# A change to a kernel

A Trainium2 kernel in Tile. Each change is traced through the code before it is run; then its result is given, and at the end why.

## The inputs

From the reference program:

~~~python
kernel_name = 'mk_gnn_ffn_d1_gnn_r8_d2da37'
~~~

The reference program's inputs, by name, type and shape:

~~~text
x: float32 [6250, 256]
src: int32 [200000]
dst: int32 [200000]
L0_gnn_W1: float32 [256, 256]
L0_gnn_b1: float32 [256]
L0_gnn_W2: float32 [256, 256]
L0_gnn_b2: float32 [256]
L0_gnn_W3: float32 [256, 256]
L0_gnn_b3: float32 [256]
L0_ffn_attention_mask: float32 [8, 1, 1, 512]
L0_ffn_wr: float32 [256, 1]
L0_ffn_br: float32 [1]
L0_ffn_w1: float32 [256, 1024]
L0_ffn_b1: float32 [1024]
L0_ffn_w2: float32 [1024, 256]
L0_ffn_b2: float32 [256]
~~~

## The kernel

This version passes the check below.

~~~python
from contextlib import ExitStack
import concourse.bass as bass
import concourse.tile as tile
from concourse import mybir
from concourse.bass import ds
from concourse._compat import with_exitstack
FP = mybir.dt.float32
BF = mybir.dt.bfloat16
I32 = mybir.dt.int32
U16 = mybir.dt.uint16
AF = mybir.ActivationFunctionType
OP = mybir.AluOpType
PSUM = bass.MemoryType.PSUM
DRAM = bass.MemoryType.DRAM
P = 128
N = 6250
D = 256
KD = D // P
E = 200000
H = 1024
KH = H // P
NT = (N + P - 1) // P
NP = NT * P
LAST = N - (NT - 1) * P
EPS = 1e-5
EC = (E + P - 1) // P
ELAST = E - (P - 1) * EC
GC = 2
GE = GC * P
NG = (E - NT) // GE + NT
NCH = NG * GC
NSLOT = NCH * P
LAG = 2
TOP = 3124
TC = (TOP + P - 1) // P
FAR = float(1 << 26)
LOWEST = -3.4028234663852886e38
@with_exitstack
def tile_gcn_then_mixture_of_depths_ffn(
    ctx: ExitStack,
    tc: tile.TileContext,
    x: bass.AP,
    src: bass.AP,
    dst: bass.AP,
    w_g: list,
    b_g: list,
    wr: bass.AP,
    br: bass.AP,
    w1: bass.AP,
    b1: bass.AP,
    w2: bass.AP,
    b2: bass.AP,
    out: bass.AP,
):
    nc = tc.nc
    consts = ctx.enter_context(tc.tile_pool(name="consts", bufs=1))
    big = ctx.enter_context(tc.tile_pool(name="big", bufs=1))
    dram = ctx.enter_context(tc.tile_pool(name="dram", bufs=1, space=DRAM))
    work = ctx.enter_context(tc.tile_pool(name="work", bufs=3))
    small = ctx.enter_context(tc.tile_pool(name="small", bufs=4))
    ps_a = ctx.enter_context(tc.tile_pool(name="ps_a", bufs=3, space=PSUM))
    ps_t = ctx.enter_context(tc.tile_pool(name="ps_t", bufs=2, space=PSUM))
    ps_m = ctx.enter_context(tc.tile_pool(name="ps_m", bufs=2, space=PSUM))
    ps_1 = ctx.enter_context(tc.tile_pool(name="ps_1", bufs=1, space=PSUM))
    slots = dram.tile([NSLOT, 2], I32, name="slots")
    table = dram.tile([NP, D], FP, name="table")
    rows = dram.tile([NP, 2 * D], FP, name="rows")
    picks = dram.tile([TC * P, 2], I32, name="picks")
    iota_i = consts.tile([P, P], I32, name="iota_i")
    nc.gpsimd.iota(iota_i, pattern=[[1, P]], base=0, channel_multiplier=0)
    diff_i = consts.tile([P, P], I32, name="diff_i")
    nc.gpsimd.iota(diff_i, pattern=[[1, P]], base=0, channel_multiplier=-1)
    part_i = consts.tile([P, 1], I32, name="part_i")
    nc.gpsimd.iota(part_i, pattern=[[0, 1]], base=0, channel_multiplier=1)
    group_i = consts.tile([P, NG], I32, name="group_i")
    nc.gpsimd.iota(group_i, pattern=[[1, NG]], base=0, channel_multiplier=0)
    node_i = consts.tile([P, NT], I32, name="node_i")
    nc.gpsimd.iota(node_i, pattern=[[P, NT]], base=0, channel_multiplier=1)
    iota = consts.tile([P, P], FP, name="iota")
    nc.vector.tensor_copy(iota, iota_i)
    iota_b = consts.tile([P, P], BF, name="iota_b")
    nc.vector.tensor_copy(iota_b, iota_i)
    ident = consts.tile([P, P], FP, name="ident")
    nc.vector.tensor_scalar(ident, diff_i, 0.0, None, op0=OP.is_equal)
    above = consts.tile([P, P], FP, name="above")
    nc.vector.tensor_scalar(above, diff_i, 0.0, None, op0=OP.is_gt)
    upto = consts.tile([P, P], FP, name="upto")
    nc.vector.tensor_scalar(upto, diff_i, 0.0, None, op0=OP.is_ge)
    before = consts.tile([P, P], FP, name="before")
    nc.vector.tensor_scalar(before, diff_i, 0.0, None, op0=OP.is_lt)
    ones = consts.tile([P, P], FP, name="ones")
    nc.vector.memset(ones, 1.0)
    h = big.tile([P, NT, D], FP, name="h")
    wg_sb = []
    bg_sb = []
    sort = ExitStack()
    sp = sort.enter_context(tc.tile_pool(name="sort", bufs=1))
    sp2 = sort.enter_context(tc.tile_pool(name="sort2", bufs=2))
    dst_i = sp.tile([P, EC], I32, name="dst_i")
    src_i = sp.tile([P, EC], I32, name="src_i")
    nc.vector.memset(dst_i[96:, ELAST:], NP)
    nc.vector.memset(src_i[96:, ELAST:], 0)
    for t_sb, t_in in ((dst_i, dst), (src_i, src)):
        nc.sync.dma_start(t_sb[: P - 1, :], t_in[: (P - 1) * EC].rearrange("(p c) -> p c", c=EC))
        nc.sync.dma_start(t_sb[P - 1 :, :ELAST], t_in[(P - 1) * EC :].rearrange("(p c) -> p c", p=1))
    nc.vector.memset(h[96:, NT - 1, :], 0.0)
    for a in range(0, NT - 1, 12):
        nc.scalar.dma_start(h[:, a : a + 12, :], x[a * P : (a + 12) * P, :].rearrange("(t p) d -> p t d", p=P))
    nc.scalar.dma_start(h[:LAST, NT - 1, :], x[(NT - 1) * P :, :])
    for i in range(3):
        w_sb = consts.tile([P, KD, D], FP, name=f"wg{i}")
        nc.sync.dma_start(w_sb, w_g[i].rearrange("(k p) f -> p k f", p=P))
        wg_sb.append(w_sb)
        b_sb = consts.tile([P, D], FP, name=f"bg{i}")
        nc.sync.dma_start(b_sb, b_g[i][None, :].to_broadcast([P, D]))
        bg_sb.append(b_sb)
    t_i = sp.tile([P, EC], I32, name="t_i")
    nc.vector.tensor_scalar(t_i, dst_i, 7, None, op0=OP.logical_shift_right)
    pair = sp.tile([P, EC, 2], I32, name="pair")
    nc.vector.tensor_copy(pair[:, :, 0], src_i)
    nc.vector.tensor_scalar(pair[:, :, 1], dst_i, P - 1, None, op0=OP.bitwise_and)
    t_b = sp.tile([P, EC], BF, name="t_b")
    nc.vector.tensor_copy(t_b, t_i)
    lo_b = sp.tile([P, EC], BF, name="lo_b")
    nc.vector.tensor_copy(lo_b, pair[:, :, 1])
    ones_e = sp.tile([P, EC], BF, name="ones_e")
    nc.vector.memset(ones_e, 1.0)
    fill = sp.tile([P, NCH, 2], I32, name="fill")
    nc.gpsimd.memset(fill, -1)
    nc.gpsimd.tensor_copy(fill[:, :, 0], part_i.to_broadcast([P, NCH]))
    nc.sync.dma_start(slots.rearrange("(p k) two -> p (k two)", p=P), fill.rearrange("p k two -> p (k two)"))
    mine = sp.tile([P, NT], FP, name="mine")
    for t in range(NT):
        m = sp2.tile([P, EC], BF, name="mask")
        nc.vector.tensor_scalar(m, t_b, float(t), None, op0=OP.is_equal, op1=OP.add, accum_out=mine[:, t : t + 1])
    ps_pre = ps_m.tile([P, NT], FP, name="ps_m")
    nc.tensor.matmul(ps_pre, above, mine, start=True, stop=True)
    pre = sp.tile([P, NT], FP, name="pre")
    nc.vector.tensor_copy(pre, ps_pre)
    ps_cnt = ps_m.tile([P, NT], FP, name="ps_m")
    nc.tensor.matmul(ps_cnt, ones, mine, start=True, stop=True)
    ng_i = sp.tile([P, NT], I32, name="ng_i")
    nc.vector.tensor_scalar(ng_i, ps_cnt, float(GE - 1), None, op0=OP.add)
    nc.vector.tensor_scalar(ng_i, ng_i, GE.bit_length() - 1, None, op0=OP.logical_shift_right)
    ng = sp.tile([P, NT], FP, name="ng")
    nc.vector.tensor_copy(ng, ng_i)
    gend = sp.tile([P, NT], FP, name="gend")
    nc.vector.tensor_tensor_scan(gend, ones[:, :NT], ng, 0.0, op0=OP.mult, op1=OP.add)
    first = sp.tile([P, NT], FP, name="first")
    nc.vector.tensor_sub(first, gend, ng)
    nc.vector.scalar_tensor_tensor(first, first, float(GE), pre, op0=OP.mult, op1=OP.add)
    nc.vector.tensor_scalar(first, first, -1.0, None, op0=OP.add)
    ps_col = ps_m.tile([P, 1], FP, name="ps_m")
    nc.tensor.matmul(ps_col[:NT, :], mine, ones[:, :1], start=True, stop=True)
    col_i = sp.tile([P, 1], I32, name="col_i")
    nc.vector.tensor_scalar(col_i[:NT, :], ps_col[:NT, :], float(GE - 1), None, op0=OP.add)
    nc.vector.tensor_scalar(col_i[:NT, :], col_i[:NT, :], GE.bit_length() - 1, None, op0=OP.logical_shift_right)
    col = sp.tile([P, 1], FP, name="col")
    nc.vector.tensor_copy(col[:NT, :], col_i[:NT, :])
    ps_end = ps_m.tile([P, 1], FP, name="ps_m")
    nc.tensor.matmul(ps_end[:NT, :], upto[:NT, :NT], col[:NT, :], start=True, stop=True)
    end_c = sp.tile([P, 1], FP, name="end_c")
    nc.vector.tensor_copy(end_c[:NT, :], ps_end[:NT, :])
    ended = sp.tile([P, NG], FP, name="ended")
    nc.vector.tensor_scalar(ended[:NT, :], group_i[:NT, :], end_c[:NT, :], None, op0=OP.is_ge)
    tile_of = consts.tile([P, NG], I32, name="tile_of")
    for a in range(0, NG, 512):
        b = min(NG, a + 512)
        ps_of = ps_m.tile([P, 512], FP, name="ps_m")
        nc.tensor.matmul(ps_of[:1, : b - a], ones[:NT, :1], ended[:NT, a:b], start=True, stop=True)
        nc.vector.tensor_scalar(tile_of[:1, a:b], ps_of[:1, : b - a], float(NT - 1), None, op0=OP.min)
    place = sp.tile([P, EC], FP, name="place")
    nc.vector.memset(place, FAR)
    for t in range(NT):
        m = sp2.tile([P, EC], BF, name="mask")
        nc.vector.tensor_scalar(m, t_b, float(t), None, op0=OP.is_equal)
        run = sp2.tile([P, EC], FP, name="run")
        nc.vector.tensor_tensor_scan(run, ones_e, m, first[:, t : t + 1], op0=OP.mult, op1=OP.add)
        nc.vector.copy_predicated(place, m.bitcast(U16), run)
    nc.vector.tensor_copy(t_i, place)
    nc.vector.tensor_scalar(dst_i, t_i, P - 1, None, op0=OP.bitwise_and)
    nc.vector.tensor_scalar(t_i, t_i, 7, None, op0=OP.logical_shift_right)
    nc.vector.scalar_tensor_tensor(dst_i, dst_i, float(NCH), t_i, op0=OP.mult, op1=OP.add)
    for c in range(EC):
        s = nc.gpsimd.indirect_dma_start(
            out=slots,
            out_offset=bass.IndirectOffsetOnAxis(ap=dst_i[:, c : c + 1], axis=0),
            in_=pair[:, c, :],
            in_offset=None,
            bounds_check=NSLOT - 1,
            oob_is_err=False,
        )
        tc.declare_no_dep(s.ins, group="slots", reason="each edge has a row of its own")
        tc.add_to_no_dep_group("slots", s.ins)
    ps_deg = ps_1.tile([P, NT], FP, name="ps_1")
    BC = 16
    for a in range(0, EC, BC):
        n = min(BC, EC - a)
        oh_lo = sp2.tile([P, BC, P], BF, name="oh_lo")
        oh_t = sp2.tile([P, BC, NT], BF, name="oh_t")
        nc.vector.tensor_tensor(
            oh_lo[:, :n],
            lo_b[:, a : a + n, None].to_broadcast([P, n, P]),
            iota_b[:, None, :].to_broadcast([P, n, P]),
            op=OP.is_equal,
        )
        nc.vector.tensor_tensor(
            oh_t[:, :n],
            t_b[:, a : a + n, None].to_broadcast([P, n, NT]),
            iota_b[:, None, :NT].to_broadcast([P, n, NT]),
            op=OP.is_equal,
        )
        for j in range(n):
            nc.tensor.matmul(ps_deg, oh_lo[:, j, :], oh_t[:, j, :], start=(a + j == 0), stop=(a + j == EC - 1))
    def rsqrt(r, v, n):
        nc.scalar.activation(r, v, AF.Sqrt)
        nc.vector.reciprocal(r, r)
        e = small.tile([P, NT], FP, name="newton")[:, :n]
        nc.vector.tensor_mul(e, r, r)
        nc.vector.tensor_mul(e, e, v)
        nc.vector.tensor_scalar(e, e, -0.5, 1.5, op0=OP.mult, op1=OP.add)
        nc.vector.tensor_mul(r, r, e)
    deg = consts.tile([P, NT], FP, name="deg")
    nc.vector.tensor_scalar(deg, ps_deg, 1.0, None, op0=OP.add)
    dinv = consts.tile([P, NT], FP, name="dinv")
    rsqrt(dinv, deg, NT)
    def stats(mv, rstd):
        for t in range(NT):
            st = small.tile([P, 6], FP, name="bn")
            nc.vector.bn_stats(st, h[:, t, :])
            nc.vector.bn_aggr(mv[:, t, :], st)
        var = small.tile([P, NT], FP, name="var")
        nc.vector.tensor_scalar(var, mv[:, :, 1], EPS, None, op0=OP.add)
        rsqrt(rstd, var, NT)
    mv1 = consts.tile([P, NT, 2], FP, name="mv1")
    rstd1 = consts.tile([P, NT], FP, name="rstd1")
    stats(mv1, rstd1)
    sort.close()
    graph = ExitStack()
    gp = graph.enter_context(tc.tile_pool(name="graph", bufs=1))
    gp8 = graph.enter_context(tc.tile_pool(name="graph8", bufs=8))
    slot = gp.tile([P, NCH, 2], I32, name="slot")
    nc.sync.dma_start(slot.rearrange("p k two -> p (k two)"), slots.rearrange("(p k) two -> p (k two)", p=P))
    local = gp.tile([P, NCH], FP, name="local")
    nc.vector.tensor_copy(local, slot[:, :, 1])
    def to_columns(z, name):
        pt = ps_t.tile([P, KD, P], FP, name="ps_t")
        for k in range(KD):
            nc.tensor.transpose(pt[:, k, :], z[:, k * P : (k + 1) * P], ident)
        zt = work.tile([P, KD, P], FP, name=name)
        nc.scalar.activation(zt, pt, AF.Copy)
        return zt
    for layer in range(3):
        for t in range(NT):
            z = work.tile([P, D], FP, name="z")
            if layer == 0:
                nc.vector.tensor_scalar(
                    z, h[:, t, :], mv1[:, t, 0:1], rstd1[:, t : t + 1], op0=OP.subtract, op1=OP.mult
                )
            else:
                nc.vector.scalar_tensor_tensor(
                    z, h[:, t, :], dinv[:, t : t + 1], bg_sb[layer - 1], op0=OP.mult, op1=OP.add
                )
                nc.vector.tensor_relu(z, z)
            zt = to_columns(z, "zt")
            pm = ps_m.tile([P, D], FP, name="ps_m")
            for k in range(KD):
                nc.tensor.matmul(pm, zt[:, k, :], wg_sb[layer][:, k, :], start=(k == 0), stop=(k == KD - 1))
            nc.scalar.activation(h[:, t, :], pm, AF.Copy, scale=dinv[:, t : t + 1])
            nc.sync.dma_start(table[t * P : (t + 1) * P, :], h[:, t, :])
        with tc.manual_schedule(engines={mybir.EngineType.DVE}):
            sums = {}
            for g in range(NG + LAG):
                if g < NG:
                    msg = gp8.tile([P, GC, D], FP, name="msg")
                    for j in range(GC):
                        nc.gpsimd.indirect_dma_start(
                            out=msg[:, j, :],
                            out_offset=None,
                            in_=table,
                            in_offset=bass.IndirectOffsetOnAxis(ap=slot[:, g * GC + j, 0:1], axis=0),
                        )
                    sel = gp8.tile([P, GC, P], FP, name="sel")
                    nc.vector.tensor_tensor(
                        sel,
                        iota[:, None, :].to_broadcast([P, GC, P]),
                        local[:, g * GC : (g + 1) * GC, None].to_broadcast([P, GC, P]),
                        op=OP.is_equal,
                    )
                    pa = ps_a.tile([P, D], FP, name="ps_a")
                    for j in range(GC):
                        nc.tensor.matmul(pa, sel[:, j, :], msg[:, j, :], start=(j == 0), stop=(j == GC - 1))
                    sums[g] = pa
                if g >= LAG:
                    t = nc.vector.value_load(tile_of[:1, g - LAG : g - LAG + 1], min_val=0, max_val=NT - 1)
                    nc.vector.tensor_add(h[:, ds(t, 1), :], h[:, ds(t, 1), :], sums.pop(g - LAG)[:, None, :])
    graph.close()
    ffn = ctx.enter_context(tc.tile_pool(name="ffn", bufs=1))
    ffn4 = ctx.enter_context(tc.tile_pool(name="ffn4", bufs=4))
    ranks = ExitStack()
    rk = ranks.enter_context(tc.tile_pool(name="ranks", bufs=1))
    rk2 = ranks.enter_context(tc.tile_pool(name="ranks2", bufs=2))
    w1_sb = ffn.tile([P, KD, H], FP, name="w1_sb")
    nc.scalar.dma_start(w1_sb, w1.rearrange("(k p) f -> p k f", p=P))
    w2_sb = ffn.tile([P, KH, D], FP, name="w2_sb")
    nc.scalar.dma_start(w2_sb, w2.rearrange("(k p) f -> p k f", p=P))
    b1_sb = ffn.tile([P, KH], FP, name="b1_sb")
    with nc.allow_non_contiguous_dma(reason="a small bias, by partition"):
        nc.scalar.dma_start(b1_sb, b1.rearrange("(k p) -> p k", p=P))
    b2_sb = ffn.tile([P, D], FP, name="b2_sb")
    nc.scalar.dma_start(b2_sb, b2[None, :].to_broadcast([P, D]))
    wr_sb = ffn.tile([P, D], FP, name="wr_sb")
    nc.scalar.dma_start(wr_sb, wr.rearrange("d o -> o d").to_broadcast([P, D]))
    br_sb = ffn.tile([P, 1], FP, name="br_sb")
    nc.scalar.dma_start(br_sb, br[None, :].to_broadcast([P, 1]))
    for t in range(NT):
        n = P if t < NT - 1 else LAST
        xt = ffn4.tile([P, D], FP, name="xt")
        if n < P:
            nc.vector.memset(xt[96:, :], 0.0)
        nc.sync.dma_start(xt[:n, :], x[t * P : t * P + n, :])
        nc.vector.scalar_tensor_tensor(
            h[:, t, :], h[:, t, :], dinv[:, t : t + 1], bg_sb[2], op0=OP.mult, op1=OP.add
        )
        nc.vector.tensor_add(h[:, t, :], h[:, t, :], xt)
    mv2 = ffn.tile([P, NT, 2], FP, name="mv2")
    rstd2 = ffn.tile([P, NT], FP, name="rstd2")
    stats(mv2, rstd2)
    weight = ffn.tile([P, NT], FP, name="weight")
    for t in range(NT):
        n = P if t < NT - 1 else LAST
        ys = ffn4.tile([P, 2, D], FP, name="ys")
        nc.vector.tensor_scalar(
            ys[:, 0, :], h[:, t, :], mv2[:, t, 0:1], rstd2[:, t : t + 1], op0=OP.subtract, op1=OP.mult
        )
        junk = rk2.tile([P, D], FP, name="junk")
        nc.vector.scalar_tensor_tensor(
            junk, ys[:, 0, :], 1.0, wr_sb, op0=OP.mult, op1=OP.mult, accum_out=weight[:, t : t + 1]
        )
        nc.gpsimd.tensor_add(ys[:, 1, :], h[:, t, :], ys[:, 0, :])
        nc.sync.dma_start(rows[t * P : (t + 1) * P, :], ys.rearrange("p s d -> p (s d)"))
        nc.scalar.dma_start(out[t * P : t * P + n, :], ys[:n, 1, :])
    nc.vector.tensor_scalar(weight, weight, br_sb, None, op0=OP.add)
    real = ffn.tile([P, NT], I32, name="real")
    nc.vector.tensor_scalar(real, node_i, float(N), None, op0=OP.is_lt)
    key = ffn.tile([P, NT], FP, name="key")
    nc.vector.memset(key, LOWEST)
    nc.vector.copy_predicated(key, real, weight)
    line = rk.tile([P, NT, P], FP, name="line")
    for a in range(0, NT, 4):
        n = min(4, NT - a)
        pl = ps_t.tile([P, 4, P], FP, name="ps_t")
        for j in range(n):
            nc.tensor.transpose(pl[:, j, :], key[:, a + j : a + j + 1].to_broadcast([P, P]), ident)
        nc.scalar.activation(line[:, a : a + n, :], pl[:, :n, :], AF.Copy)
    higher = ffn.tile([P, 3, NT], FP, name="higher")
    nc.vector.memset(higher[:, 0, :1], 0.0)
    line2 = line.rearrange("p t j -> p (t j)")
    for t in range(NT):
        at = key[:, t : t + 1]
        over = rk2.tile([P, NP], BF, name="over")
        if t:
            nc.vector.tensor_scalar(
                over[:, : t * P], line2[:, : t * P], at, None,
                op0=OP.is_ge, op1=OP.add, accum_out=higher[:, 0, t : t + 1],
            )
        nc.vector.tensor_scalar(
            over[:, t * P :], line2[:, t * P :], at, None,
            op0=OP.is_gt, op1=OP.add, accum_out=higher[:, 1, t : t + 1],
        )
        same = rk2.tile([P, P], FP, name="same")
        nc.vector.scalar_tensor_tensor(
            same, line[:, t, :], at, before, op0=OP.is_equal, op1=OP.mult, accum_out=higher[:, 2, t : t + 1]
        )
    rank = ffn.tile([P, NT], FP, name="rank")
    nc.vector.tensor_add(rank, higher[:, 0, :], higher[:, 1, :])
    nc.vector.tensor_add(rank, rank, higher[:, 2, :])
    late = ffn.tile([P, NT], FP, name="late")
    nc.vector.tensor_scalar(late, rank, float(TOP), FAR, op0=OP.is_ge, op1=OP.mult)
    nc.vector.tensor_add(late, late, rank)
    rank_i = ffn.tile([P, NT], I32, name="rank_i")
    nc.vector.tensor_copy(rank_i, late)
    where = ffn.tile([P, NT], I32, name="where")
    nc.vector.tensor_scalar(where, rank_i, P - 1, None, op0=OP.bitwise_and)
    nc.vector.tensor_scalar(rank_i, rank_i, 7, None, op0=OP.logical_shift_right)
    nc.vector.scalar_tensor_tensor(where, where, float(TC), rank_i, op0=OP.mult, op1=OP.add)
    chosen = ffn.tile([P, NT, 2], I32, name="chosen")
    nc.vector.tensor_copy(chosen[:, :, 0], node_i)
    nc.vector.tensor_copy(chosen[:, :, 1].bitcast(FP), weight)
    none = ffn.tile([P, TC, 2], I32, name="none")
    nc.gpsimd.memset(none, 0)
    nc.gpsimd.memset(none[:, :, 0], N)
    nc.sync.dma_start(picks.rearrange("(p k) two -> p (k two)", p=P), none.rearrange("p k two -> p (k two)"))
    for t in range(NT):
        s = nc.gpsimd.indirect_dma_start(
            out=picks,
            out_offset=bass.IndirectOffsetOnAxis(ap=where[:, t : t + 1], axis=0),
            in_=chosen[:, t, :],
            in_offset=None,
            bounds_check=TC * P - 1,
            oob_is_err=False,
        )
        tc.declare_no_dep(s.ins, group="picks", reason="each rank has a row of its own")
        tc.add_to_no_dep_group("picks", s.ins)
    pick = ffn.tile([P, TC, 2], I32, name="pick")
    nc.sync.dma_start(pick.rearrange("p k two -> p (k two)"), picks.rearrange("(p k) two -> p (k two)", p=P))
    ranks.close()
    ffn2 = ctx.enter_context(tc.tile_pool(name="ffn2", bufs=2))
    for a in range(0, TC, 4):
        n = min(4, TC - a)
        got = []
        yt = ffn2.tile([P, KD, 4 * P], FP, name="yt")
        for j in range(n):
            ysg = ffn4.tile([P, 2, D], FP, name="ysg", bufs=8)
            nc.gpsimd.indirect_dma_start(
                out=ysg.rearrange("p s d -> p (s d)"),
                out_offset=None,
                in_=rows,
                in_offset=bass.IndirectOffsetOnAxis(ap=pick[:, a + j, 0:1], axis=0),
            )
            got.append(ysg)
            pt = ps_t.tile([P, KD, P], FP, name="ps_t")
            for k in range(KD):
                nc.tensor.transpose(pt[:, k, :], ysg[:, 0, k * P : (k + 1) * P], ident)
            nc.vector.tensor_copy(yt[:, :, j * P : (j + 1) * P], pt)
        ht = ffn2.tile([P, KH, 4 * P], FP, name="ht")
        for f in range(KH):
            ph = ps_m.tile([P, 4 * P], FP, name="ps_m")
            for k in range(KD):
                nc.tensor.matmul(
                    ph[:, : n * P], w1_sb[:, k, f * P : (f + 1) * P], yt[:, k, : n * P],
                    start=(k == 0), stop=(k == KD - 1),
                )
            nc.scalar.activation(ht[:, f, : n * P], ph[:, : n * P], AF.Gelu_apprx_tanh, bias=b1_sb[:, f : f + 1])
        for j in range(n):
            po = ps_a.tile([P, D], FP, name="ps_a")
            for f in range(KH):
                nc.tensor.matmul(
                    po, ht[:, f, j * P : (j + 1) * P], w2_sb[:, f, :], start=(f == 0), stop=(f == KH - 1)
                )
            o = ffn4.tile([P, D], FP, name="o")
            nc.vector.tensor_add(o, po, b2_sb)
            nc.vector.scalar_tensor_tensor(
                o, o, pick[:, a + j, 1:2].bitcast(FP), got[j][:, 1, :], op0=OP.mult, op1=OP.add
            )
            s = nc.gpsimd.indirect_dma_start(
                out=out,
                out_offset=bass.IndirectOffsetOnAxis(ap=pick[:, a + j, 0:1], axis=0),
                in_=o,
                in_offset=None,
                bounds_check=N - 1,
                oob_is_err=False,
            )
            tc.declare_no_dep(s.ins, group="out", reason="each chosen node is another row")
            tc.add_to_no_dep_group("out", s.ins)
_G = ["L0_gnn_W1", "L0_gnn_W2", "L0_gnn_W3", "L0_gnn_b1", "L0_gnn_b2", "L0_gnn_b3"]
_F = ["L0_ffn_wr", "L0_ffn_br", "L0_ffn_w1", "L0_ffn_b1", "L0_ffn_w2", "L0_ffn_b2"]
def kernel(**inputs):
    import numpy as np
    import concourse.bacc as bacc
    from concourse.bass_utils import run_bass_kernel_spmd
    nc = bacc.Bacc("TRN2", target_bir_lowering=False, num_devices=1)
    arrays, aps = {}, {}
    for name in ["x", "src", "dst"] + _G + _F:
        a = np.ascontiguousarray(inputs[name])
        arrays[f"in_{name}"] = a
        aps[name] = nc.dram_tensor(f"in_{name}", a.shape, mybir.dt.from_np(a.dtype), kind="ExternalInput").ap()
    out = nc.dram_tensor("out_0", (N, D), FP, kind="ExternalOutput").ap()
    g = [aps[n] for n in _G]
    with tile.TileContext(nc) as tc:
        tile_gcn_then_mixture_of_depths_ffn(
            tc, aps["x"], aps["src"], aps["dst"], g[:3], g[3:], *(aps[n] for n in _F), out
        )
    r = run_bass_kernel_spmd(nc, [arrays], core_ids=[0])
    return r.results[0]["out_0"]
~~~

## The check

Each version is built for the chip and then run in the instruction-level simulator with its race detector on. The run must end, and the outputs must be finite and agree with the reference within bounds. A version can fail by a data race, a semaphore race, a deadlock, NaN or inf, wrong values, a read of memory that it has not written, or a refusal by the build. The simulator fills memory that was never written with NaN and refuses most reads of bytes that still belong to an earlier tile. Tile gives a tile its slot at its first write; tiles of one tag take their slots in the order in which the code first writes them, while other ready work may be reordered; a deadlock over slots is found when the kernel is built.

## Change 1, to the kernel above

~~~diff
--- before.py
+++ after.py
@@ -1,14 +1,18 @@
 from contextlib import ExitStack
+from math import ceil, sqrt
 import concourse.bass as bass
 import concourse.tile as tile
 from concourse import mybir
 from concourse.bass import ds
 from concourse._compat import with_exitstack
 FP = mybir.dt.float32
+FR = mybir.dt.float32r
+F16 = mybir.dt.float16
 BF = mybir.dt.bfloat16
 I32 = mybir.dt.int32
 U16 = mybir.dt.uint16
 AF = mybir.ActivationFunctionType
+AX = mybir.AxisListType
 OP = mybir.AluOpType
 PSUM = bass.MemoryType.PSUM
 DRAM = bass.MemoryType.DRAM
@@ -23,6 +27,518 @@
 NP = NT * P
 LAST = N - (NT - 1) * P
 EPS = 1e-5
+TOP = 3124
+TC = (TOP + P - 1) // P
+FAR = float(1 << 26)
+LOWEST = -3.4028234663852886e38
+NOWHERE = 1 << 20
+EXACT = 2048
+RC = 400
+RN = E // RC
+K = 8
+WMAX = 4
+PIECE = 7
+BANK = 512
+def chunks_of(a, b):
+    n = E * (sqrt(min(b, N) / N) - sqrt(min(a, N) / N))
+    return max(1, ceil((n + 5 * sqrt(n)) / P))
+def windows():
+    banks = []
+    for t in range(NT):
+        n = P if t < NT - 1 else LAST
+        best = None
+        for width in (4, 3, 2):
+            made = []
+            for d in range(0, n, width):
+                w = min(width, n - d)
+                a = t * P + d
+                made.append((a, w, chunks_of(a, a + w)))
+            cost = sum(c * (P + NT * width) for _, _, c in made)
+            if best is None or cost < best[0]:
+                best = (cost, width, made)
+        _, width, made = best
+        per = BANK // (NT * width)
+        banks.append([made[i : i + per] for i in range(0, len(made), per)])
+    return banks
+BANKS = windows()
+SLOTS = [(a, w, c) for t in BANKS for bank in t for a, w, n in bank for c in range(n)]
+SC = ceil(len(SLOTS) / P)
+WIDTH = [w for _, w, _ in SLOTS]
+MOST = [max(n for bank in t for _, _, n in bank) for t in BANKS]
+GROUPS = [(0, 1), (1, 6), (6, SC)]
+@with_exitstack
+def by_counts(
+    ctx: ExitStack,
+    tc: tile.TileContext,
+    x: bass.AP,
+    src: bass.AP,
+    dst: bass.AP,
+    plan: bass.AP,
+    w_g: list,
+    b_g: list,
+    wr: bass.AP,
+    br: bass.AP,
+    w1: bass.AP,
+    b1: bass.AP,
+    w2: bass.AP,
+    b2: bass.AP,
+    out: bass.AP,
+    flag: bass.AP,
+):
+    nc = tc.nc
+    keep = ctx.enter_context(tc.tile_pool(name="keep", bufs=1))
+    dram = ctx.enter_context(tc.tile_pool(name="c_dram", bufs=1, space=DRAM))
+    work = ctx.enter_context(tc.tile_pool(name="c_work", bufs=2))
+    small = ctx.enter_context(tc.tile_pool(name="c_small", bufs=4))
+    ps_t = ctx.enter_context(tc.tile_pool(name="c_ps_t", bufs=2, space=PSUM))
+    ps_m = ctx.enter_context(tc.tile_pool(name="c_ps_m", bufs=2, space=PSUM))
+    rows = dram.tile([NP, 2 * D], FP, name="c_rows")
+    picks = dram.tile([TC * P, 2], I32, name="c_picks")
+    counts = dram.tile([NT, P, NT * P], F16, name="counts")
+    ends = {}
+    for name, t_in, past in (("dst", dst, NOWHERE), ("src", src, 0)):
+        ends[name] = dram.tile([E + P, 1], I32, name=f"{name}_p")
+    diff_i = keep.tile([P, P], I32, name="c_diff_i")
+    nc.gpsimd.iota(diff_i, pattern=[[1, P]], base=0, channel_multiplier=-1)
+    node_i = keep.tile([P, NT], I32, name="c_node_i")
+    nc.gpsimd.iota(node_i, pattern=[[P, NT]], base=0, channel_multiplier=1)
+    ident = keep.tile([P, P], FP, name="c_ident")
+    nc.vector.tensor_scalar(ident, diff_i, 0.0, None, op0=OP.is_equal)
+    ident_h = keep.tile([P, P], F16, name="c_ident_h")
+    nc.vector.tensor_copy(ident_h, ident)
+    before = keep.tile([P, P], FP, name="c_before")
+    nc.vector.tensor_scalar(before, diff_i, 0.0, None, op0=OP.is_lt)
+    ones = keep.tile([P, P], FP, name="c_ones")
+    nc.vector.memset(ones, 1.0)
+    wg_sb = []
+    bg_sb = []
+    for i in range(3):
+        w_sb = keep.tile([P, KD, D], FP, name=f"c_wg{i}")
+        nc.scalar.dma_start(w_sb, w_g[i].rearrange("(k p) f -> p k f", p=P))
+        wg_sb.append(w_sb)
+        b_sb = keep.tile([P, D], FP, name=f"c_bg{i}")
+        nc.scalar.dma_start(b_sb, b_g[i][None, :].to_broadcast([P, D]))
+        bg_sb.append(b_sb)
+    deg = keep.tile([P, NT], FP, name="c_deg")
+    dinv = keep.tile([P, NT], FP, name="c_dinv")
+    bad = keep.tile([P, 3], FP, name="bad")
+    nc.vector.memset(bad, 0.0)
+    def rsqrt(r, v, n):
+        nc.scalar.activation(r, v, AF.Sqrt)
+        nc.vector.reciprocal(r, r)
+        e = small.tile([P, NT], FP, name="c_newton")[:, :n]
+        nc.vector.tensor_mul(e, r, r)
+        nc.vector.tensor_mul(e, e, v)
+        nc.vector.tensor_scalar(e, e, -0.5, 1.5, op0=OP.mult, op1=OP.add)
+        nc.vector.tensor_mul(r, r, e)
+    def to_columns(z, name, func):
+        pt = ps_t.tile([P, KD, P], FP, name="c_pt")
+        for k in range(KD):
+            nc.tensor.transpose(pt[:, k, :], z[:, k * P : (k + 1) * P], ident)
+        zt = work.tile([P, KD, P], FP, name=name)
+        nc.scalar.activation(zt, pt, func)
+        return zt
+    def times(zt, w_sb):
+        pm = ps_m.tile([P, D], FP, name="c_pm")
+        for k in range(KD):
+            nc.tensor.matmul(pm, zt[:, k, :], w_sb[:, k, :], start=(k == 0), stop=(k == KD - 1))
+        return pm
+    gnn = ExitStack()
+    gnn1 = gnn.enter_context(tc.tile_pool(name="gnn1", bufs=1))
+    hl = gnn1.tile([P, NT, 2, D], FR, name="hl")
+    build = ExitStack()
+    b1p = build.enter_context(tc.tile_pool(name="b1p", bufs=1))
+    b2p = build.enter_context(tc.tile_pool(name="b2p", bufs=2))
+    b4p = build.enter_context(tc.tile_pool(name="b4p", bufs=4))
+    ps_b = build.enter_context(tc.tile_pool(name="ps_b", bufs=3, space=PSUM))
+    for name, t_in, past in (("dst", dst, NOWHERE), ("src", src, 0)):
+        p_end = small.tile([P, 1], I32, name=f"past_{name}")
+        nc.vector.memset(p_end, past)
+        nc.sync.dma_start(ends[name][E:, :], p_end)
+        nc.sync.dma_start(ends[name][:E, 0].rearrange("(a b) -> a b", a=16), t_in.rearrange("(a b) -> a b", a=16))
+    dst_rows = dst.rearrange("(r c) -> r c", c=RC)
+    head_i = b1p.tile([1, RN], I32, name="head_i")
+    with nc.allow_non_contiguous_dma(reason="the first of each row"):
+        nc.sync.dma_start(head_i, dst_rows[:, 0:1].rearrange("r one -> one r"))
+    plan_sb = b1p.tile([P, 4, SC], FP, name="plan_sb")
+    nc.sync.dma_start(plan_sb, plan)
+    head_f = b1p.tile([1, RN], FP, name="head_f")
+    nc.vector.tensor_copy(head_f, head_i)
+    ps_h = ps_b.tile([P, RN], FP, name="ps_b")
+    nc.tensor.matmul(ps_h, ones[:1, :], head_f, start=True, stop=True)
+    heads = b1p.tile([P, RN], FP, name="heads")
+    nc.scalar.activation(heads, ps_h, AF.Copy)
+    def first_edge(node, n, name):
+        c1 = b1p.tile([P, n], FP, name=f"c1_{name}")
+        for c in range(n):
+            junk = b2p.tile([P, RN], BF, name="junk_h")
+            nc.vector.tensor_scalar(
+                junk, heads, node[:, c : c + 1], None, op0=OP.is_lt, op1=OP.add, accum_out=c1[:, c : c + 1]
+            )
+        nc.vector.tensor_scalar(c1, c1, -1.0, 0.0, op0=OP.add, op1=OP.max)
+        r_i = b1p.tile([P, n], I32, name=f"ri_{name}")
+        nc.vector.tensor_copy(r_i, c1)
+        c2 = b1p.tile([P, n], FP, name=f"c2_{name}")
+        for c in range(n):
+            row = b4p.tile([P, RC], I32, name="row")
+            nc.gpsimd.indirect_dma_start(
+                out=row, out_offset=None, in_=dst_rows,
+                in_offset=bass.IndirectOffsetOnAxis(ap=r_i[:, c : c + 1], axis=0),
+            )
+            junk = b2p.tile([P, RC], BF, name="junk_r")
+            nc.vector.tensor_scalar(
+                junk, row.bitcast(U16)[:, ::2], node[:, c : c + 1], None,
+                op0=OP.is_lt, op1=OP.add, accum_out=c2[:, c : c + 1],
+            )
+        nc.vector.scalar_tensor_tensor(c2, c1, float(RC), c2, op0=OP.mult, op1=OP.add)
+        return c2
+    codes = b1p.tile([P, 2, SC * P], F16, name="codes")
+    found = b1p.tile([P, SC], FP, name="found")
+    for a, b in GROUPS:
+        n = b - a
+        start = first_edge(plan_sb[:, 0, a:b], n, f"s{a}")
+        nc.vector.tensor_add(start, start, plan_sb[:, 1, a:b])
+        nc.vector.tensor_scalar(start, start, float(E), None, op0=OP.min)
+        at = b1p.tile([P, n], I32, name=f"at{a}")
+        nc.vector.tensor_copy(at, start)
+        for c in range(n):
+            got = {}
+            for name in ("dst", "src"):
+                got[name] = b4p.tile([P, P], I32, name=f"got_{name}")
+                nc.gpsimd.indirect_dma_start(
+                    out=got[name], out_offset=None, in_=ends[name],
+                    in_offset=bass.IndirectOffsetOnAxis(ap=at[:, c : c + 1], axis=0),
+                )
+            width = plan_sb[:, 2, a + c : a + c + 1]
+            hi_i = b2p.tile([P, P], I32, name="hi_i")
+            nc.vector.tensor_scalar(hi_i, got["src"], 7, None, op0=OP.logical_shift_right)
+            lo_i = b2p.tile([P, P], I32, name="lo_i")
+            nc.vector.tensor_scalar(lo_i, got["src"], P - 1, None, op0=OP.bitwise_and)
+            both = b2p.tile([P, 2, P], FP, name="both")
+            nc.vector.tensor_copy(both[:, 1, :], lo_i)
+            j1 = b2p.tile([P, P], FP, name="j1")
+            nc.vector.tensor_scalar(j1, got["dst"], plan_sb[:, 0, a + c : a + c + 1], 1.0, op0=OP.subtract, op1=OP.add)
+            code = b2p.tile([P, P], FP, name="code")
+            nc.vector.scalar_tensor_tensor(code, hi_i, width, j1, op0=OP.mult, op1=OP.add)
+            mask = b2p.tile([P, P], FP, name="mask")
+            nc.vector.tensor_scalar(
+                mask, j1, width, None, op0=OP.is_le, op1=OP.add, accum_out=found[:, a + c : a + c + 1]
+            )
+            nc.vector.tensor_mul(both[:, 0, :], code, mask)
+            pt = ps_t.tile([P, 2, P], FP, name="c_pt")
+            for k in range(2):
+                nc.tensor.transpose(pt[:, k, :], both[:, k, :], ident)
+            nc.scalar.activation(codes[:, :, (a + c) * P : (a + c + 1) * P], pt, AF.Copy)
+    nc.vector.tensor_reduce(bad[:, 2:3], found, axis=AX.X, op=OP.add)
+    up_i = b1p.tile([P, P], I32, name="up_i")
+    nc.gpsimd.iota(up_i, pattern=[[1, P]], base=0, channel_multiplier=0)
+    up_w = b1p.tile([P, NT * WMAX, K], F16, name="up_w")
+    up_l = b1p.tile([P, P, K], F16, name="up_l")
+    nc.gpsimd.iota(up_w, pattern=[[1, NT * WMAX], [0, K]], base=1, channel_multiplier=0, allow_small_or_imprecise_dtypes=True)
+    nc.gpsimd.iota(up_l, pattern=[[1, P], [0, K]], base=0, channel_multiplier=0, allow_small_or_imprecise_dtypes=True)
+    s = 0
+    hot_w = hot_l = None
+    for t in range(NT):
+        strip = b2p.tile([P, NT, P], F16, name="strip")
+        for bank in BANKS[t]:
+            pb = ps_b.tile([P, 512], FP, name="ps_b")
+            at = 0
+            for node, width, chunks in bank:
+                for c in range(chunks):
+                    k = s % K
+                    if k == 0:
+                        wide = NT * max(WIDTH[s : s + K])
+                        hot_w = b2p.tile([P, NT * WMAX, K], F16, name="hot_w")
+                        nc.vector.tensor_tensor(
+                            hot_w[:, :wide, :], up_w[:, :wide, :],
+                            codes[:, 0, None, s : s + K].to_broadcast([P, wide, K]), op=OP.is_equal,
+                        )
+                        hot_l = b2p.tile([P, P, K], F16, name="hot_l")
+                        nc.vector.tensor_tensor(
+                            hot_l, up_l, codes[:, 1, None, s : s + K].to_broadcast([P, P, K]), op=OP.is_equal
+                        )
+                    nc.tensor.matmul(
+                        pb[:, at : at + NT * width], hot_l[:, :, k], hot_w[:, : NT * width, k],
+                        start=(c == 0), stop=(c == chunks - 1),
+                    )
+                    s += 1
+                at += NT * width
+            at = 0
+            i = 0
+            while i < len(bank):
+                node, width, _ = bank[i]
+                n = sum(1 for w in bank[i:] if w[1] == width)
+                d0 = node - t * P
+                nc.scalar.activation(
+                    strip[:, :, d0 : d0 + n * width].rearrange("p h (a j) -> p a h j", j=width),
+                    pb[:, at : at + n * NT * width].rearrange("p (a h j) -> p a h j", a=n, j=width),
+                    AF.Copy,
+                )
+                at += n * NT * width
+                i += n
+        if MOST[t] * P >= EXACT:
+            top = small.tile([P, 1], FP, name="top")
+            nc.vector.tensor_reduce(top, strip, axis=AX.XY, op=OP.max)
+            nc.vector.tensor_scalar(top, top, float(EXACT), None, op0=OP.is_ge)
+            nc.vector.tensor_add(bad[:, 1:2], bad[:, 1:2], top)
+        nc.vector.tensor_add(strip[:, t, :], strip[:, t, :], ident_h)
+        nc.sync.dma_start(counts[t], strip.rearrange("p h d -> p (h d)"))
+    node_f = b1p.tile([P, NT], FP, name="node_f")
+    nc.vector.tensor_scalar(node_f, node_i, 1.0, None, op0=OP.add)
+    upto = b1p.tile([P, NT + 1], FP, name="upto")
+    nc.vector.memset(upto[:, 0:1], 0.0)
+    nc.vector.tensor_copy(upto[:, 1:], first_edge(node_f, NT, "d"))
+    up1 = b1p.tile([P, P], FP, name="up1")
+    nc.vector.tensor_scalar(up1, diff_i, 1.0, None, op0=OP.is_equal)
+    last = b1p.tile([P, P], FP, name="last")
+    nc.vector.tensor_scalar(last, diff_i, float(1 - P), None, op0=OP.is_equal)
+    ps_d = ps_b.tile([P, NT], FP, name="ps_b")
+    nc.tensor.matmul(ps_d, up1, upto[:, 1:], start=True, stop=False)
+    nc.tensor.matmul(ps_d, last, upto[:, :NT], start=False, stop=True)
+    nc.vector.tensor_sub(deg, upto[:, 1:], ps_d)
+    nc.vector.tensor_scalar(deg, deg, 1.0, 1.0, op0=OP.add, op1=OP.max)
+    rsqrt(dinv, deg, NT)
+    SR = RN // 4
+    downs = b1p.tile([SR, 4], FP, name="downs")
+    for i in range(4):
+        here = b4p.tile([P, RC], I32, name="row")[:SR, :]
+        then = b4p.tile([P, RC], I32, name="row")[:SR, :]
+        a = i * SR * RC
+        nc.scalar.dma_start(here, dst[a : a + SR * RC].rearrange("(p c) -> p c", p=SR))
+        nc.scalar.dma_start(then, ends["dst"][a + 1 : a + SR * RC + 1, 0].rearrange("(p c) -> p c", p=SR))
+        down = b2p.tile([P, RC], BF, name="junk_r")[:SR, :]
+        nc.vector.tensor_tensor(down, here, then, op=OP.is_gt)
+        nc.vector.tensor_reduce(downs[:, i : i + 1], down, axis=AX.X, op=OP.add)
+    nc.vector.tensor_reduce(bad[:SR, 0:1], downs, axis=AX.X, op=OP.add)
+    for t in range(NT):
+        n = P if t < NT - 1 else LAST
+        xt = b4p.tile([P, D], FP, name="c_xt")
+        if n < P:
+            nc.vector.memset(xt[96:, :], 0.0)
+        nc.scalar.dma_start(xt[:n, :], x[t * P : t * P + n, :])
+        st = small.tile([P, 6], FP, name="c_bn")
+        nc.vector.bn_stats(st, xt)
+        mv = small.tile([P, 2], FP, name="c_mv")
+        nc.vector.bn_aggr(mv, st)
+        rstd = small.tile([P, 1], FP, name="c_rstd")
+        var = small.tile([P, 1], FP, name="c_var")
+        nc.vector.tensor_scalar(var, mv[:, 1:2], EPS, None, op0=OP.add)
+        rsqrt(rstd, var, 1)
+        z = work.tile([P, D], FP, name="c_z")
+        nc.vector.tensor_scalar(z, xt, mv[:, 0:1], rstd, op0=OP.subtract, op1=OP.mult)
+        pm = times(to_columns(z, "c_zt", AF.Copy), wg_sb[0])
+        nc.scalar.activation(hl[:, t, 0, :], pm, AF.Copy, scale=dinv[:, t : t + 1])
+        nc.vector.scalar_tensor_tensor(
+            hl[:, t, 1, :], pm, dinv[:, t : t + 1], hl[:, t, 0, :].bitcast(FP), op0=OP.mult, op1=OP.subtract
+        )
+    build.close()
+    lay = ExitStack()
+    hp = ctx.enter_context(tc.tile_pool(name="hp", bufs=1, side="right"))
+    h = hp.tile([P, NT, D], FP, name="c_h")
+    l2p = lay.enter_context(tc.tile_pool(name="l2p", bufs=2))
+    l4p = lay.enter_context(tc.tile_pool(name="l4p", bufs=4))
+    ps_a = lay.enter_context(tc.tile_pool(name="c_ps_a", bufs=3, space=PSUM))
+    for layer in range(3):
+        if layer:
+            for t in range(NT):
+                nc.scalar.activation(hl[:, t, 0, :], h[:, t, :], AF.Copy)
+                nc.vector.tensor_sub(hl[:, t, 1, :], h[:, t, :], hl[:, t, 0, :].bitcast(FP))
+        for t in range(NT):
+            strip = l2p.tile([P, NT, P], F16, name="strip_in")
+            nc.sync.dma_start(strip.rearrange("p h d -> p (h d)"), counts[t])
+            pa = ps_a.tile([P, 2 * D], FP, name="c_pa")
+            for i in range(NT // PIECE):
+                piece = l4p.tile([P, PIECE, P], FR, name="piece")
+                if i % 2:
+                    nc.scalar.activation(piece, strip[:, i * PIECE : (i + 1) * PIECE, :], AF.Copy)
+                else:
+                    nc.vector.tensor_copy(piece, strip[:, i * PIECE : (i + 1) * PIECE, :])
+                for j in range(PIECE):
+                    q = i * PIECE + j
+                    nc.tensor.matmul(
+                        pa, piece[:, j, :], hl[:, q].rearrange("p two d -> p (two d)"), start=(q == 0), stop=(q == NT - 1)
+                    )
+            z = work.tile([P, D], FP, name="c_z")
+            nc.vector.scalar_tensor_tensor(
+                z, pa[:, :D], dinv[:, t : t + 1], bg_sb[layer], op0=OP.mult, op1=OP.add
+            )
+            if layer < 2:
+                nc.vector.scalar_tensor_tensor(z, pa[:, D:], dinv[:, t : t + 1], z, op0=OP.mult, op1=OP.add)
+                pm = times(to_columns(z, "c_zt", AF.Relu), wg_sb[layer + 1])
+                nc.scalar.activation(h[:, t, :], pm, AF.Copy, scale=dinv[:, t : t + 1])
+            else:
+                n = P if t < NT - 1 else LAST
+                xt = l2p.tile([P, D], FP, name="c_xt2")
+                if n < P:
+                    nc.vector.memset(xt[96:, :], 0.0)
+                nc.scalar.dma_start(xt[:n, :], x[t * P : t * P + n, :])
+                nc.vector.scalar_tensor_tensor(z, pa[:, D:], dinv[:, t : t + 1], z, op0=OP.mult, op1=OP.add)
+                nc.vector.tensor_add(h[:, t, :], z, xt)
+    lay.close()
+    gnn.close()
+    ps_o = ctx.enter_context(tc.tile_pool(name="c_ps_o", bufs=3, space=PSUM))
+    ffn = ctx.enter_context(tc.tile_pool(name="c_ffn", bufs=1))
+    ffn4 = ctx.enter_context(tc.tile_pool(name="c_ffn4", bufs=4))
+    ranks = ExitStack()
+    rk = ranks.enter_context(tc.tile_pool(name="c_ranks", bufs=1))
+    rk2 = ranks.enter_context(tc.tile_pool(name="c_ranks2", bufs=2))
+    w1_sb = ffn.tile([P, KD, H], FP, name="w1_sb")
+    nc.scalar.dma_start(w1_sb, w1.rearrange("(k p) f -> p k f", p=P))
+    w2_sb = ffn.tile([P, KH, D], FP, name="w2_sb")
+    nc.scalar.dma_start(w2_sb, w2.rearrange("(k p) f -> p k f", p=P))
+    b1_sb = ffn.tile([P, KH], FP, name="b1_sb")
+    with nc.allow_non_contiguous_dma(reason="a small bias, by partition"):
+        nc.scalar.dma_start(b1_sb, b1.rearrange("(k p) -> p k", p=P))
+    b2_sb = ffn.tile([P, D], FP, name="b2_sb")
+    nc.scalar.dma_start(b2_sb, b2[None, :].to_broadcast([P, D]))
+    wr_sb = ffn.tile([P, D], FP, name="wr_sb")
+    nc.scalar.dma_start(wr_sb, wr.rearrange("d o -> o d").to_broadcast([P, D]))
+    br_sb = ffn.tile([P, 1], FP, name="br_sb")
+    nc.scalar.dma_start(br_sb, br[None, :].to_broadcast([P, 1]))
+    mv2 = ffn.tile([P, NT, 2], FP, name="mv2")
+    rstd2 = ffn.tile([P, NT], FP, name="rstd2")
+    for t in range(NT):
+        st = small.tile([P, 6], FP, name="c_bn")
+        nc.vector.bn_stats(st, h[:, t, :])
+        nc.vector.bn_aggr(mv2[:, t, :], st)
+    var2 = ffn.tile([P, NT], FP, name="var2")
+    nc.vector.tensor_scalar(var2, mv2[:, :, 1], EPS, None, op0=OP.add)
+    rsqrt(rstd2, var2, NT)
+    weight = ffn.tile([P, NT], FP, name="weight")
+    for t in range(NT):
+        n = P if t < NT - 1 else LAST
+        ys = ffn4.tile([P, 2, D], FP, name="ys")
+        nc.vector.tensor_scalar(
+            ys[:, 0, :], h[:, t, :], mv2[:, t, 0:1], rstd2[:, t : t + 1], op0=OP.subtract, op1=OP.mult
+        )
+        junk = rk2.tile([P, D], FP, name="junk")
+        nc.vector.scalar_tensor_tensor(
+            junk, ys[:, 0, :], 1.0, wr_sb, op0=OP.mult, op1=OP.mult, accum_out=weight[:, t : t + 1]
+        )
+        nc.gpsimd.tensor_add(ys[:, 1, :], h[:, t, :], ys[:, 0, :])
+        nc.sync.dma_start(rows[t * P : (t + 1) * P, :], ys.rearrange("p s d -> p (s d)"))
+        nc.scalar.dma_start(out[t * P : t * P + n, :], ys[:n, 1, :])
+    nc.vector.tensor_scalar(weight, weight, br_sb, None, op0=OP.add)
+    real = ffn.tile([P, NT], I32, name="real")
+    nc.vector.tensor_scalar(real, node_i, float(N), None, op0=OP.is_lt)
+    key = ffn.tile([P, NT], FP, name="key")
+    nc.vector.memset(key, LOWEST)
+    nc.vector.copy_predicated(key, real, weight)
+    line = rk.tile([P, NT, P], FP, name="line")
+    for a in range(0, NT, 4):
+        n = min(4, NT - a)
+        pl = ps_t.tile([P, 4, P], FP, name="c_pt")
+        for j in range(n):
+            nc.tensor.transpose(pl[:, j, :], key[:, a + j : a + j + 1].to_broadcast([P, P]), ident)
+        nc.scalar.activation(line[:, a : a + n, :], pl[:, :n, :], AF.Copy)
+    higher = ffn.tile([P, 3, NT], FP, name="higher")
+    nc.vector.memset(higher[:, 0, :1], 0.0)
+    line2 = line.rearrange("p t j -> p (t j)")
+    for t in range(NT):
+        at = key[:, t : t + 1]
+        over = rk2.tile([P, NP], BF, name="over")
+        if t:
+            nc.vector.tensor_scalar(
+                over[:, : t * P], line2[:, : t * P], at, None,
+                op0=OP.is_ge, op1=OP.add, accum_out=higher[:, 0, t : t + 1],
+            )
+        nc.vector.tensor_scalar(
+            over[:, t * P :], line2[:, t * P :], at, None,
+            op0=OP.is_gt, op1=OP.add, accum_out=higher[:, 1, t : t + 1],
+        )
+        same = rk2.tile([P, P], FP, name="same")
+        nc.vector.scalar_tensor_tensor(
+            same, line[:, t, :], at, before, op0=OP.is_equal, op1=OP.mult, accum_out=higher[:, 2, t : t + 1]
+        )
+    rank = ffn.tile([P, NT], FP, name="rank")
+    nc.vector.tensor_add(rank, higher[:, 0, :], higher[:, 1, :])
+    nc.vector.tensor_add(rank, rank, higher[:, 2, :])
+    late = ffn.tile([P, NT], FP, name="late")
+    nc.vector.tensor_scalar(late, rank, float(TOP), FAR, op0=OP.is_ge, op1=OP.mult)
+    nc.vector.tensor_add(late, late, rank)
+    rank_i = ffn.tile([P, NT], I32, name="rank_i")
+    nc.vector.tensor_copy(rank_i, late)
+    where = ffn.tile([P, NT], I32, name="where")
+    nc.vector.tensor_scalar(where, rank_i, P - 1, None, op0=OP.bitwise_and)
+    nc.vector.tensor_scalar(rank_i, rank_i, 7, None, op0=OP.logical_shift_right)
+    nc.vector.scalar_tensor_tensor(where, where, float(TC), rank_i, op0=OP.mult, op1=OP.add)
+    chosen = ffn.tile([P, NT, 2], I32, name="chosen")
+    nc.vector.tensor_copy(chosen[:, :, 0], node_i)
+    nc.vector.tensor_copy(chosen[:, :, 1].bitcast(FP), weight)
+    none = ffn.tile([P, TC, 2], I32, name="none")
+    nc.gpsimd.memset(none, 0)
+    nc.gpsimd.memset(none[:, :, 0], N)
+    nc.sync.dma_start(picks.rearrange("(p k) two -> p (k two)", p=P), none.rearrange("p k two -> p (k two)"))
+    for t in range(NT):
+        s = nc.gpsimd.indirect_dma_start(
+            out=picks,
+            out_offset=bass.IndirectOffsetOnAxis(ap=where[:, t : t + 1], axis=0),
+            in_=chosen[:, t, :],
+            in_offset=None,
+            bounds_check=TC * P - 1,
+            oob_is_err=False,
+        )
+        tc.declare_no_dep(s.ins, group="picks", reason="each rank has a row of its own")
+        tc.add_to_no_dep_group("picks", s.ins)
+    pick = ffn.tile([P, TC, 2], I32, name="pick")
+    nc.sync.dma_start(pick.rearrange("p k two -> p (k two)"), picks.rearrange("(p k) two -> p (k two)", p=P))
+    ranks.close()
+    ffn2 = ctx.enter_context(tc.tile_pool(name="c_ffn2", bufs=2))
+    for a in range(0, TC, 4):
+        n = min(4, TC - a)
+        got = []
+        yt = ffn2.tile([P, KD, 4 * P], FP, name="yt")
+        for j in range(n):
+            ysg = ffn4.tile([P, 2, D], FP, name="ysg", bufs=8)
+            nc.gpsimd.indirect_dma_start(
+                out=ysg.rearrange("p s d -> p (s d)"),
+                out_offset=None,
+                in_=rows,
+                in_offset=bass.IndirectOffsetOnAxis(ap=pick[:, a + j, 0:1], axis=0),
+            )
+            got.append(ysg)
+            pt = ps_t.tile([P, KD, P], FP, name="c_pt")
+            for k in range(KD):
+                nc.tensor.transpose(pt[:, k, :], ysg[:, 0, k * P : (k + 1) * P], ident)
+            nc.vector.tensor_copy(yt[:, :, j * P : (j + 1) * P], pt)
+        ht = ffn2.tile([P, KH, 4 * P], FP, name="ht")
+        for f in range(KH):
+            ph = ps_m.tile([P, 4 * P], FP, name="c_pm")
+            for k in range(KD):
+                nc.tensor.matmul(
+                    ph[:, : n * P], w1_sb[:, k, f * P : (f + 1) * P], yt[:, k, : n * P],
+                    start=(k == 0), stop=(k == KD - 1),
+                )
+            nc.scalar.activation(ht[:, f, : n * P], ph[:, : n * P], AF.Gelu_apprx_tanh, bias=b1_sb[:, f : f + 1])
+        for j in range(n):
+            po = ps_o.tile([P, D], FP, name="c_po")
+            for f in range(KH):
+                nc.tensor.matmul(
+                    po, ht[:, f, j * P : (j + 1) * P], w2_sb[:, f, :], start=(f == 0), stop=(f == KH - 1)
+                )
+            o = ffn4.tile([P, D], FP, name="o")
+            nc.vector.tensor_add(o, po, b2_sb)
+            nc.vector.scalar_tensor_tensor(
+                o, o, pick[:, a + j, 1:2].bitcast(FP), got[j][:, 1, :], op0=OP.mult, op1=OP.add
+            )
+            s = nc.gpsimd.indirect_dma_start(
+                out=out,
+                out_offset=bass.IndirectOffsetOnAxis(ap=pick[:, a + j, 0:1], axis=0),
+                in_=o,
+                in_offset=None,
+                bounds_check=N - 1,
+                oob_is_err=False,
+            )
+            tc.declare_no_dep(s.ins, group="out", reason="each chosen node is another row")
+            tc.add_to_no_dep_group("out", s.ins)
+    ps_f = ps_o.tile([P, 3], FP, name="c_po")
+    nc.tensor.matmul(ps_f, ones, bad, start=True, stop=True)
+    says = ffn.tile([P, 4], FP, name="says")
+    nc.vector.tensor_copy(says[:, :3], ps_f)
+    nc.vector.tensor_scalar(says[:, 2:3], says[:, 2:3], float(E), None, op0=OP.not_equal)
+    nc.vector.tensor_add(says[:, 3:], says[:, 0:1], says[:, 1:2])
+    nc.vector.tensor_add(says[:, 3:], says[:, 3:], says[:, 2:3])
+    nc.vector.tensor_scalar(flag, says[:1, 3:], 0.0, None, op0=OP.is_gt)
 EC = (E + P - 1) // P
 ELAST = E - (P - 1) * EC
 GC = 2
@@ -31,12 +547,8 @@
 NCH = NG * GC
 NSLOT = NCH * P
 LAG = 2
-TOP = 3124
-TC = (TOP + P - 1) // P
-FAR = float(1 << 26)
-LOWEST = -3.4028234663852886e38
 @with_exitstack
-def tile_gcn_then_mixture_of_depths_ffn(
+def by_gathers(
     ctx: ExitStack,
     tc: tile.TileContext,
     x: bass.AP,
@@ -461,15 +973,25 @@
     from concourse.bass_utils import run_bass_kernel_spmd
     nc = bacc.Bacc("TRN2", target_bir_lowering=False, num_devices=1)
     arrays, aps = {}, {}
-    for name in ["x", "src", "dst"] + _G + _F:
-        a = np.ascontiguousarray(inputs[name])
+    plan = np.zeros((4, SC * P), np.float32)
+    plan[1, len(SLOTS) :] = E
+    for s, (a, w, c) in enumerate(SLOTS):
+        plan[:3, s] = a, c * P, w
+    plan = plan.reshape(4, SC, P).transpose(2, 0, 1)
+    for name, a in [(n, inputs[n]) for n in ["x", "src", "dst"] + _G + _F] + [("plan", plan)]:
+        a = np.ascontiguousarray(a)
         arrays[f"in_{name}"] = a
         aps[name] = nc.dram_tensor(f"in_{name}", a.shape, mybir.dt.from_np(a.dtype), kind="ExternalInput").ap()
     out = nc.dram_tensor("out_0", (N, D), FP, kind="ExternalOutput").ap()
     g = [aps[n] for n in _G]
     with tile.TileContext(nc) as tc:
-        tile_gcn_then_mixture_of_depths_ffn(
-            tc, aps["x"], aps["src"], aps["dst"], g[:3], g[3:], *(aps[n] for n in _F), out
-        )
+        edges = (aps["x"], aps["src"], aps["dst"])
+        rest = (g[:3], g[3:], *(aps[n] for n in _F), out)
+        with tc.tile_pool(name="flags", bufs=1) as pool:
+            flag = pool.tile([1, 1], I32, name="flag")
+            by_counts(tc, *edges, aps["plan"], *rest, flag)
+            other = nc.values_load(flag[:1, :1], min_val=0, max_val=1)
+        with tc.If(other > 0):
+            by_gathers(tc, *edges, *rest)
     r = run_bass_kernel_spmd(nc, [arrays], core_ids=[0])
     return r.results[0]["out_0"]
~~~

### Trace

1. Hunks in order.
- Imports: `FR`, `F16`, `AX`, `ceil`, `sqrt`.
- Constants moved up; host-side `windows()`, `BANKS`, `SLOTS`, `GROUPS`.
- New `by_counts`: DRAM `counts`, `ends`, `c_rows`, `c_picks`; SBUF `hl` (float32r), `codes`, `strip`, `c_h`; PSUM pools `c_ps_t`, `c_ps_m`, `ps_b`, `c_ps_a`, `c_ps_o`; an FFN copy; `flag`.
- The old function becomes `by_gathers`.
- `kernel` adds the input `plan`, then `values_load(flag)` and `tc.If(other > 0)`.

2. Input assumption. `chunks_of` presumes `dst` sorted, with cumulative share sqrt(a/N). `setup_inputs` is not printed, so it cannot be settled whether that holds. If it does not, `downs` or `found` raises `flag`, and `by_gathers` rewrites every row of `out`. The fast path must still run cleanly in that case.

3. PSUM banks. `c_ps_t` takes 2 (largest `[P,4,P]` fp32 = 2 KiB) and `c_ps_m` takes 2. `ps_b`, `c_ps_a` and `c_ps_o` take 3 each and are open one at a time, giving 7 of 8. The `ctx` pools close on return, before `by_gathers` opens its 8. Matmul widths are `ps_h` 500, `pa` 512 and `pb` at most 490 (width 2: per = 512//98 = 5; width 4: 2×196 = 392; width 3: 3×147 = 441). All fit one bank.

4. Several groups in one `pb`. Does a later `start=(c == 0)` spoil an earlier window? The Trainium skill, "PSUM — Partial Sum Buffer", states that a first matmul clears the written-bits of the bank and leaves the data. The loop `for c in range(chunks)` ends a window before the next starts, and matmuls run in program order. Each finished window keeps its data, so nothing is spoiled.

5. Column decode. `code = hi*width + j1` with `j1` in 1..width. `up_w` has `base=1`, so column index = hi·width + j − 1, matching `"p (a h j) -> p a h j"`. The largest code is 48·4+4 = 196, exact in fp16. Masked lanes get code 0 and match nothing. `wide = NT * max(WIDTH[s : s + K])` covers every `hot_w[:, : NT * width, k]` read of that group of 8. In the last group `s : s + K` stays under SC·P, because P is a multiple of K. Padding slots are written with `start` = E, dst = NOWHERE and mask 0.

6. Masks. With sorted `dst`, `start` is the first edge with dst ≥ node, so `j1` ≥ 1 and `is_le width` is enough. Each edge is counted once and `found` sums to E when the chunk budgets hold. With unsorted `dst`, negative `j1` give finite codes only. The magnitude is at most about 6250, under the fp16 limit, so no inf results. NOWHERE times mask 0 gives 0 in fp32 before the fp16 copy.

7. Gathers from `ends`. `at` ≤ E by `op0=OP.min`, and 128 elements from E end at E+127, inside `[E + P, 1]`. `ends[name][E:]` is written from `p_end` and `[:E]` by a DRAM copy. The gather has source rows of one element and a destination row of 128. The Trainium skill does not say how the length per index is chosen, so this stays an open build risk. In `first_edge`, `c1` lies in 0..499 after `add -1, max 0`, and `dst_rows` has 500 rows. `row.bitcast(U16)[:, ::2]` reads the low halves, valid since dst < 65536.

8. Writes of `strip`. For t < 48, the windows cover d = 0..127. A narrow final window (width 3: 128 = 42·3 + 2) is last in its bank, so `n = sum(1 for w in bank[i:] if w[1] == width)` counts only the contiguous equal ones. All 128 columns are written.

9. The last tile. For t = 48, `n = P if t < NT - 1 else LAST` gives LAST = 6250 − 6144 = 106, and `range(0, n, width)` stops at d = 105. The activations write `strip[:, :, d0 : d0 + n * width]` for columns 0..105 only. Columns 106..127 of all 49 `h` planes are not written under this tile before its first full-width read, and no `memset` of `strip` is printed.

10. Reads of that tile. `nc.vector.tensor_add(strip[:, t, :], strip[:, t, :], ident_h)` reads plane 48 over all 128 columns. `nc.sync.dma_start(counts[t], strip.rearrange("p h d -> p (h d)"))` reads everything. The tag `strip` lives in `b2p` with `bufs=2`, so the tile of t = 48 takes a slot used by an earlier strip. Columns 106..127 still belong to that tile, and the simulator refuses such a read. The `top` reduce needs MOST·128 ≥ 2048, that is 16 chunks. At t = 48 a width-4 window holds about 200000·4/(2·6250) = 64 edges, plus 40, giving 1 chunk, so the reduce is skipped. The `tensor_add` is therefore the first offending read. It happens on every schedule and for any input.

11. SBUF in the build phase, in bytes per partition.
- `keep`: about 12,600.
- `hl`: 49·512·4 = 100,352.
- `codes`: 512·SC. Edges alone need 1563 chunks. Late tiles use 32 windows of 1 chunk at half fill, so roughly 2,750 slots, SC ≈ 22, about 11,300.
- `b1p` rest: `head_i`, `head_f`, `heads` 6,000; `up_w` 3,136; `up_l` 2,048; small tiles about 4,000.
- `b2p` ×2: strip 12,544, `hot_w` 3,136, `hot_l` 2,048, junk 1,800, `both` 1,024, five tiles of 512 = 2,560. The sum 23,112 doubles to 46,224.
- `b4p` ×4: 1,600 + 1,024 + 1,024 = 3,648, giving 14,592.
- `work`: 4,096; `small`: about 2,000.

The total is near 206,300 against about 208 KiB = 212,992 usable per the Trainium skill, "SBUF — State Buffer". It fits by some 6.5 KB, with SC only estimated.

12. SBUF in the layer phase. `keep` 12,600, `work` and `small` 6,000, `hl` 100,352, `c_h` 50,176, `l2p` 2·(12,544+1,024) = 27,136, `l4p` 4·3,584 = 14,336. The total is 210,600, about 2,400 under the limit. `hp` opens with `side="right"` after `build.close()`, so `gnn.close()` does not cross it. The margin is thin but positive on these sums.

13. Remaining places.
- `deg`: `up1[k,m]` is 1 at m = k+1 and `last` is 1 at k = 127, m = 0, so `ps_d` holds the predecessor's count. `upto[:, 0:1]` is memset to 0.
- `then` reads `ends["dst"]` up to index E, which is the written pad.
- `bad` is fully memset before its matmul.
- `here` and `then` take two of four `row` slots, so no slot cycle forms.
- float32r outputs from VectorE and ScalarE into `hl` and `piece`, fp16 matmul operands, and an fp16 `iota` are new. The Trainium skill does not say these are refused.
- `xt[96:]` is memset before the partial load, in both uses.

14. Weighing. Possible build refusals come earlier in time but none is shown by the printed lines: the thin SBUF margins, the one-element gather source, and the float32r writers. The certain fault is steps 9–10, where the last `strip` is read over columns 106..127 that still hold an earlier strip's bytes. It is met in the build phase of `by_counts`, before any layer runs. The forecast is a refused read of another tile's data.

Verdict before the run: it reads memory that it has not written, or goes out of bounds (chance of passing: 6 in 100).

### Result

The version read memory that it had not written, or went out of bounds.

~~~text
RuntimeError: Attempt to read data for sbuf tensor strip_6557 (id: 1017) accessed memory that's potentially conflicting with
  - strip_6391 (line 242, id: 999)
~~~

## Trying a fix

Steps 9 and 10 found this fault. In the message `strip_6557` (id 1017) is the last tile's strip; `strip_6391` (id 999, line 242) is the earlier strip whose bytes remain in columns 106..127. The repair must write those columns, as zeros, before the first full-width read.

~~~diff
--- before.py
+++ after.py
@@ -277,4 +277,6 @@
                 at += n * NT * width
                 i += n
+        if t == NT - 1:
+            nc.vector.memset(strip[:, :, LAST:], 0.0)
         if MOST[t] * P >= EXACT:
             top = small.tile([P, 1], FP, name="top")
~~~

The memset writes the 49 by 22 fp16 columns that the activations skip, so `tensor_add` and the store to `counts[48]` read only written bytes. Zero is the true count there, and the self loop stays finite. No space is added, and the slot is still first written by an activation. The remaining risk lies in the layers, the final ranking and the branch on `flag`, which that run may not have reached. Chance of passing: 80 in 100.

The patched version passed the check.

The run confirms that writing columns 106..127 suffices for the check; it was not run on a chip. The patch cures the fault: those columns now hold their true count, zero, under the tile that is read. It costs one extra write in the last tile and gives up nothing of the change. The result does not show whether the branch on `flag` was taken. The check met no second fault.

## Why change 1 failed

The deciding rule is the check's own: most reads of bytes that still belong to an earlier tile are refused, this one among them. Before the change no `strip` existed, and tiles with a shortened last load, such as `h` and `xt`, got a `memset` of their tail rows before that load. The message does not name the instruction; the `tensor_add` is likely first.

By the code, only the checker objects (not run on a chip). The stale counts are finite and reach only rows 6250..6271, which no `src` names as long as every index is below `N`, and which `real` masks and `bounds_check=N - 1` drops.

The trace in hindsight. Steps 9 and 10 decided it, and they hold.

The patched version differs only by the `memset`, so the open doubts are settled for the build and the simulator: the SBUF margins of steps 11 and 12, the one-element gather source of step 7, and the float32r and fp16 operands of step 13. None of that speaks for the chip. Step 2 left the order of `dst` open, since `setup_inputs` is not printed, and steps 11 and 12 rested on estimated sizes, `SC` among them. The message does not confirm step 10's choice of the `tensor_add` over the store.

To carry over. When a loop fills a pooled tile piece by piece with a shortened last trip (`LAST` instead of `P`), compare the columns written on that trip with the full-width reads and stores that follow. Any gap needs either a write under the new tile before the first read, or reads and stores that stop at the written columns.
